# A change to a kernel

A Trainium2 kernel in Tile. Each change is traced through the code before it is run; then its result is given, and at the end why.

## The inputs

From the reference program:

~~~python
kernel_name = 'mk_adaln_d1_jaxref_r4_e0b12a'
_drawn_inputs = setup_inputs
def setup_inputs(seed: int=0):
    np.random.seed(seed)
    _w = jnp.asarray
    def _L0_attn_setup():
        import jax, jax.numpy as jnp
        import numpy as np
        key = jax.random.key(seed)
        k1, k2, k3 = jax.random.split(key, 3)
        N, S, D = (8, 512, 256)
        x = jax.random.normal(k1, (N, S, D), dtype=jnp.float32)
        std = np.sqrt(2.0 / D).astype(np.float32)
        w_lhs = jax.random.normal(k2, (1, 1, D), dtype=jnp.float32) * std
        w_rhs = jax.random.normal(k3, (1, 1, D), dtype=jnp.float32) * std
        return {'x': x, 'w_lhs': w_lhs, 'w_rhs': w_rhs}
    _L0_attn_in = _L0_attn_setup()
    def _L0_ffn_setup():
        import jax, jax.numpy as jnp
        import numpy as np
        HIDDEN = 256
        INTER = 1024
        key = jax.random.key(seed)
        k1, k2, k3, k4, k5 = jax.random.split(key, 5)
        hidden_states = jax.random.normal(k1, (4, 512, HIDDEN), dtype=jnp.float32)
        W1 = jax.random.normal(k2, (HIDDEN, INTER), dtype=jnp.float32) * (1.0 / np.sqrt(HIDDEN))
        b1 = jax.random.normal(k3, (INTER,), dtype=jnp.float32) * 0.02
        W2 = jax.random.normal(k4, (INTER, HIDDEN), dtype=jnp.float32) * (1.0 / np.sqrt(INTER))
        b2 = jax.random.normal(k5, (HIDDEN,), dtype=jnp.float32) * 0.02
        return {'hidden_states': hidden_states, 'W1': W1, 'b1': b1, 'W2': W2, 'b2': b2}
    _L0_ffn_in = _L0_ffn_setup()
    _L0_c = _w((lambda *s: np.random.randn(*s).astype(np.float32) * 0.05)(8, 256))
    _L0_wmod = _w((lambda *s: np.random.randn(*s).astype(np.float32) * 0.05)(256, 6 * 256) * 256 ** (-0.5))
    _d = {'L0_attn_x': _L0_attn_in['x'], 'L0_attn_w_lhs': _L0_attn_in['w_lhs'], 'L0_attn_w_rhs': _L0_attn_in['w_rhs'], 'L0_ffn_W1': _L0_ffn_in['W1'], 'L0_ffn_b1': _L0_ffn_in['b1'], 'L0_ffn_W2': _L0_ffn_in['W2'], 'L0_ffn_b2': _L0_ffn_in['b2'], 'L0_c': _L0_c, 'L0_wmod': _L0_wmod}
    _x0 = _d['L0_attn_x']
    _d['L0_attn_x'] = jax.random.normal(jax.random.fold_in(jax.random.key(seed), 1), (8, 1024, 256), dtype=_x0.dtype)
    del _x0
    return _d
def setup_inputs(seed=0):
    import zlib
    import numpy as np
    out = dict(_drawn_inputs(seed))
    spreads = {}
    factors = {'L0_attn_w_lhs': 8.0, 'L0_attn_w_rhs': 8.0, 'L0_ffn_b1': 8.0, 'L0_ffn_b2': 8.0}
    for name, (base, spread) in spreads.items():
        noise = np.random.default_rng([zlib.crc32(name.encode()), seed]).standard_normal(out[name].shape)
        drawn = base * np.exp(spread * noise) if base else spread * noise
        out[name] = jnp.asarray(drawn.astype(out[name].dtype))
    for name, factor in factors.items():
        out[name] = (out[name] * factor).astype(out[name].dtype)
    return out
~~~

## The kernel

This version passes the check below.

~~~python
from contextlib import ExitStack
import concourse.bass as bass
import concourse.tile as tile
from concourse import bass_isa, mybir
from concourse.bass import ds, ts
from concourse.masks import make_identity
from concourse._compat import with_exitstack
F32 = mybir.dt.float32
F32R = mybir.dt.float32r
AF = mybir.ActivationFunctionType
ALU = mybir.AluOpType
AX = mybir.AxisListType
PSUM = bass.MemoryType.PSUM
P = 128
EPS = 1e-5
GATE_MIN = 0.25
@with_exitstack
def adaln_block_kernel(
    ctx: ExitStack,
    tc: tile.TileContext,
    x: bass.AP,
    w_lhs: bass.AP,
    w_rhs: bass.AP,
    W1: bass.AP,
    b1: bass.AP,
    W2: bass.AP,
    b2: bass.AP,
    c: bass.AP,
    wmod: bass.AP,
    out: bass.AP,
):
    nc = tc.nc
    B, S, D = x.shape
    INTER = W1.shape[1]
    ND = D // P
    NI = INTER // P
    H = 512
    NH = S // H
    TH = H // P
    NT = S // P
    G = B * NH
    HW = D + 2
    const = ctx.enter_context(tc.tile_pool(name="const", bufs=1))
    sb = ctx.enter_context(tc.tile_pool(name="sb", bufs=2))
    ps = ctx.enter_context(tc.tile_pool(name="ps", bufs=2, space=PSUM))
    dram = ctx.enter_context(tc.tile_pool(name="dram", bufs=1, space=bass.MemoryType.DRAM))
    def bank(tag, name, bufs):
        return ps.tile([P, H], F32, tag=tag, name=name, bufs=bufs)
    def acc_bank(name):
        return bank("acc", name, 4)
    def tr_bank(name):
        return bank("tr", name, 2)
    def s_tile(name):
        return sb.tile([P, H], F32, tag="s", name=name, bufs=12)
    def row_tile(name):
        return sb.tile([P, D], F32, tag="row", name=name, bufs=4)
    c_sb = row_tile("c_sb")[:B]
    nc.sync.dma_start(out=c_sb, in_=c)
    NV = NI + 2 * ND
    vecs = const.tile([NV, P], F32, name="vecs")
    nc.scalar.dma_start(out=vecs[0:NI, :], in_=b1.rearrange("(k p) -> k p", p=P))
    nc.scalar.dma_start(
        out=vecs[NI : NI + ND, :], in_=w_lhs.rearrange("a b (k p) -> (a b k) p", p=P)
    )
    nc.scalar.dma_start(
        out=vecs[NI + ND : NV, :], in_=w_rhs.rearrange("a b (k p) -> (a b k) p", p=P)
    )
    wm = {}
    def load_wm(n, eng):
        for k in range(ND):
            wm[k, n] = s_tile(f"wm_{k}_{n}")
            eng.dma_start(out=wm[k, n], in_=wmod[ts(k, P), ts(n, H)])
    load_wm(0, nc.sync)
    xl_t = {}
    def load_x(b, g):
        t = sb.tile([P, TH, D], F32, tag="xl", name=f"xl_{b}_{g}", bufs=4)
        nc.sync.dma_start(
            out=t, in_=x[b, ds(g * H, H), :].rearrange("(t p) d -> p t d", p=P)
        )
        xl_t[b, g] = t
    load_x(0, 0)
    load_x(0, 1)
    w1_t, w2_t = {}, {}
    def load_w1():
        for k in range(ND):
            for j in range(INTER // H):
                t = sb.tile([P, H], F32, tag=f"f{'hl'[j]}", name=f"w1s_{k}_{j}", bufs=3)
                nc.sync.dma_start(out=t, in_=W1[ts(k, P), ts(j, H)])
                w1_t[k, j] = t
    def load_w2():
        for j in range(2):
            t = sb.tile([P, NI // 2, D], F32, tag="xl", name=f"w2s_{j}", bufs=4)
            nc.sync.dma_start(
                out=t,
                in_=W2[ds(j * INTER // 2, INTER // 2), :].rearrange("(i p) d -> p i d", p=P),
            )
            w2_t[j] = t
    load_w1()
    load_wm(1, nc.sync)
    load_wm(2, nc.sync)
    b2_sb = row_tile("b2_sb")[:B]
    nc.sync.dma_start(out=b2_sb, in_=b2.partition_broadcast(B))
    load_w2()
    ident = const.tile([P, P], F32, name="ident")
    make_identity(nc, ident)
    neghalf = const.tile([P, TH], F32, name="neghalf")
    nc.gpsimd.memset(neghalf, -0.5)
    pt = tr_bank("pt_c")
    for k in range(ND):
        nc.tensor.transpose(pt[:, ts(k, B)], c_sb[:, ts(k, P)], ident[:B, :B])
    nc.tensor.transpose(pt[:, ds(ND * B, NV)], vecs, ident[:NV, :NV])
    scT = const.tile([P, ND, B], F32, name="scT")
    cT, sT = pt[:, : ND * B], scT.rearrange("p k b -> p (k b)")
    nc.scalar.activation(sT, cT, AF.Exp, scale=-1.0)
    nc.vector.tensor_scalar(sT, sT, 1.0, None, ALU.add)
    nc.vector.reciprocal(sT, sT)
    nc.vector.tensor_tensor(sT, cT, sT, ALU.mult)
    cols = const.tile([P, NV], F32, name="cols")
    nc.vector.tensor_copy(cols, pt[:, ds(ND * B, NV)])
    b1_col = lambda i: cols[:, i : i + 1]
    wl_col = lambda k: cols[:, NI + k : NI + k + 1]
    wr_col = lambda k: cols[:, NI + ND + k : NI + ND + k + 1]
    colmod = const.tile([P, 2 * 2 * ND, B], F32, name="colmod")
    def mod_cols(which):
        pc = tr_bank(f"pmc_{which}")
        for j in range(2):
            for k2 in range(ND):
                at = (3 * which + j) * D + k2 * P
                for k in range(ND):
                    nc.tensor.matmul(
                        pc[:, ts(j * ND + k2, B)],
                        lhsT=wm[k, at // H][:, ds(at % H, P)],
                        rhs=scT[:, k, :],
                        start=(k == 0),
                        stop=(k == ND - 1),
                    )
        v = lambda j: colmod[:, ds((2 * which + j) * ND, ND), :].rearrange("p k b -> p (k b)")
        nc.vector.tensor_copy(v(0), pc[:, : ND * B])
        nc.vector.tensor_scalar(v(1), pc[:, ds(ND * B, ND * B)], 1.0, None, ALU.add)
    def shift_col(which, k, b):
        return colmod[:, 2 * which * ND + k, b : b + 1]
    def scale_col(which, k, b):
        return colmod[:, (2 * which + 1) * ND + k, b : b + 1]
    rows_d = dram.tile([4, B, D], F32, name="rows_d")
    mod_t = {}
    def mod_rows(s0, n):
        pm = acc_bank(f"pm_{s0}")[:B, : n * D]
        at = s0 * D
        for k in range(ND):
            nc.tensor.matmul(
                pm, lhsT=scT[:, k, :], rhs=wm[k, at // H][:, ds(at % H, n * D)],
                start=(k == 0), stop=(k == ND - 1),
            )
        for j in range(n):
            m = sb.tile([P, D], F32, tag="x2", name=f"mod_{s0 + j}", bufs=9)[:B]
            nc.scalar.copy(m, pm[:, ts(j, D)])
            mod_t[s0 + j] = m
    def gate(s):
        v = mod_t[s]
        sign = row_tile(f"sign_{s}")[:B]
        nc.vector.tensor_scalar(sign, v, 0.0, 2.0, ALU.is_ge, ALU.mult)
        nc.vector.tensor_scalar(sign, sign, -1.0, None, ALU.add)
        nc.vector.scalar_tensor_tensor(v, v, -1.0, v, ALU.mult, ALU.max)
        nc.vector.scalar_tensor_tensor(v, v, GATE_MIN, sign, ALU.max, ALU.mult)
    def store_rows():
        sa, ca, ga, gb = (mod_t[s] for s in (0, 1, 2, 5))
        nc.gpsimd.tensor_scalar(ca, ca, 1.0, None, ALU.add)
        nc.gpsimd.tensor_tensor(ca, ca, ga, ALU.mult)
        nc.sync.dma_start(out=rows_d[0], in_=ca)
        nc.gpsimd.tensor_tensor(sa, sa, ga, ALU.mult)
        nc.sync.dma_start(out=rows_d[1], in_=sa)
        nc.sync.dma_start(out=rows_d[2], in_=gb)
        nc.gpsimd.tensor_tensor(b2_sb, b2_sb, gb, ALU.mult)
        nc.sync.dma_start(out=rows_d[3], in_=b2_sb)
    rows_t = {}
    GATE_A, SHIFT_A, GATE_B, BIAS_B = range(4)
    def load_rows(b):
        for s in range(4):
            t = sb.tile([P, D], F32, tag=f"r{s}", name=f"r{s}_{b}", bufs=2)
            nc.sync.dma_start(out=t, in_=rows_d[s, b : b + 1].partition_broadcast(P))
            rows_t[b, s] = t
    w1h = const.tile([P, ND, INTER], F32R, name="w1h")
    w1l = const.tile([P, ND, INTER], F32R, name="w1l")
    w2h = const.tile([P, NI, D], F32R, name="w2h")
    w2l = const.tile([P, NI, D], F32R, name="w2l")
    def split(hi, lo, src, eng=nc.vector):
        nc.scalar.copy(hi, src)
        eng.tensor_tensor(lo, src, hi.bitcast(F32), ALU.subtract)
    def split_w1():
        for j in range(INTER // H):
            for k in range(ND):
                split(w1h[:, k, ts(j, H)], w1l[:, k, ts(j, H)], w1_t[k, j], nc.gpsimd)
    def split_w2():
        flat = lambda v: v.rearrange("p i d -> p (i d)")
        for j in range(NI // 2):
            sl = lambda w: flat(w[:, ts(j, 2), :])
            src = flat(w2_t[j // 2][:, ts(j % 2, 2), :])
            split(sl(w2h), sl(w2l), src, nc.gpsimd)
    def norm_stats(mv, src, name):
        st = sb.tile([P, nc.vector.BN_STATS_DIM], F32, tag="st", name=f"st_{name}", bufs=4)
        nc.vector.bn_stats(st, src)
        nc.vector.bn_aggr(mv, st)
    def rstd_of(r, var, n):
        nc.vector.tensor_scalar(r, var, EPS, None, ALU.add)
        nc.gpsimd.tensor_tensor(r, r, neghalf[:, :n], ALU.pow)
    hh = [const.tile([P, HW], F32R, name=f"hh_{t}") for t in range(NT)]
    hl = [const.tile([P, D], F32R, name=f"hl_{t}") for t in range(NT)]
    for t in range(NT):
        nc.gpsimd.memset(hh[t][:, D:HW].bitcast(F32), 1.0)
    T_t, st_t = {}, {}
    def ln1_stats(b, g, tiles=range(TH)):
        if (b, g) not in st_t:
            mv = sb.tile([P, TH, 2], F32, tag="mva", name=f"mva_{b}_{g}")
            r = sb.tile([P, TH], F32, tag="ra", name=f"ra_{b}_{g}")
            st_t[b, g] = (mv, r)
        for t in tiles:
            norm_stats(st_t[b, g][0][:, t, :], xl_t[b, g][:, t, :], f"a{b}_{g}_{t}")
    def ln1_rstd(b, g):
        mv, r = st_t[b, g]
        rstd_of(r, mv[:, :, 1], TH)
    def ln1_apply(b, g, t):
        mv, r = st_t[b, g]
        v = xl_t[b, g][:, t, :]
        nc.vector.tensor_scalar(
            v, v, mv[:, t, 0:1], r[:, t : t + 1], ALU.subtract, ALU.mult
        )
    def transpose_h(b, g, k):
        h = xl_t[b, g]
        if k == 0:
            for n in ("lh", "ll", "rh", "rl"):
                T_t[n, b, g] = sb.tile(
                    [P, ND, H], F32R, tag=f"{n}{g}", name=f"{n}_{b}_{g}", bufs=1
                )
        pt = tr_bank(f"pth_{b}_{g}_{k}")
        for t in range(TH):
            nc.tensor.transpose(pt[:, ts(t, P)], h[:, t, ts(k, P)], ident)
        nc.scalar.activation(
            pt, pt, AF.Identity, bias=shift_col(0, k, b), scale=scale_col(0, k, b)
        )
        for n, w in (("l", wl_col(k)), ("r", wr_col(k))):
            nc.scalar.activation(T_t[n + "h", b, g][:, k, :], pt, AF.Copy, scale=w)
        T_t[b, g, k] = pt
    def transpose_h_low(b, g, k):
        pt = T_t[b, g, k]
        for n, w in (("l", wl_col(k)), ("r", wr_col(k))):
            hi, lo = T_t[n + "h", b, g][:, k, :], T_t[n + "l", b, g][:, k, :]
            nc.vector.scalar_tensor_tensor(
                lo, pt, w, hi.bitcast(F32), ALU.mult, ALU.subtract
            )
    def split_h(b, t):
        src = xl_t[b, t // TH][:, t % TH, :]
        split(hh[t][:, :D], hl[t], src, nc.gpsimd)
    S_t, M_t = {}, {}
    LOWEST = -3.4028234663852886e38
    zeros = const.tile([P, H], F32, name="zeros")
    nc.gpsimd.memset(zeros, 0.0)
    def put(b, g, j, c0, src, part):
        n = src.shape[1]
        if (b, g, j) not in S_t:
            S_t[b, g, j] = s_tile(f"s_{b}_{g}_{j}")
        if b not in M_t:
            M_t[b] = sb.tile([P, NT, 3], F32, tag="m", name=f"m_{b}", bufs=2)
            nc.gpsimd.memset(M_t[b], LOWEST)
        nc.vector.tensor_tensor_reduce(
            S_t[b, g, j][:, ds(c0, n)], src, zeros[:, :n], 1.0, LOWEST,
            ALU.add, ALU.max, M_t[b][:, j, part : part + 1],
        )
    def score_rows(b, gt, i, gs, c0):
        pa = acc_bank(f"ps_{b}_{gt}_{i}_{gs}")
        o = pa[:, c0:H]
        n = 0
        for k in range(ND):
            for wn, mn in (("rh", "lh"), ("rh", "ll"), ("rl", "lh")):
                nc.tensor.matmul(
                    o,
                    lhsT=T_t[wn, b, gt][:, k, ts(i, P)],
                    rhs=T_t[mn, b, gs][:, k, c0:H],
                    start=(n == 0),
                    stop=(n == 3 * ND - 1),
                )
                n += 1
        return o
    def mirror(bank_of, name, src, c0, n, dst, part):
        pt = bank_of(f"{name}_{c0}")
        for q in range(n):
            nc.tensor.transpose(pt[:, ts(q, P)], S_t[src[q]][:, ts(c0, P)], ident)
        put(*dst, 0, pt[:, : n * P], part)
    def scores(b, g):
        base = g * TH
        def direct(gt, i, c0):
            put(b, g, gt * TH + i, c0, score_rows(b, gt, i, g, c0), 0 if gt == g else 2)
        D_ = [lambda i=i: direct(g, i, min(i, TH - 2) * P) for i in range(TH)]
        diag = [(b, g, base + q) for q in range(TH)]
        M_ = [
            lambda i=i: mirror(
                tr_bank, f"pts_{b}_{g}", diag, i, min(i, TH - 2), (b, g, base + i), 1
            )
            for i in range(1, TH)
        ]
        if g == 1:
            return D_, M_, [], []
        E_ = [lambda i=i: direct(1, i, 0) for i in range(TH)]
        below = [(b, 0, TH + q) for q in range(TH)]
        Z_ = [
            lambda i=i: mirror(acc_bank, f"ptq_{b}", below, i, TH, (b, 1, i), 2)
            for i in range(TH)
        ]
        return D_, M_, E_, Z_
    def column_max(b, g):
        mc = sb.tile([P, TH], F32, tag="mc", name=f"mc_{b}_{g}", bufs=2)
        nc.vector.tensor_reduce(mc, M_t[b][:, ts(g, TH), :], AX.X, ALU.max)
        M_t[b, g, "c"] = mc
    def spread_max(b, g):
        mc = M_t[b, g, "c"]
        pt = tr_bank(f"ptm_{b}_{g}")
        for i in range(TH):
            nc.tensor.transpose(
                pt[:, ts(i, P)], mc[:, i : i + 1].broadcast_to([P, P]), ident
            )
        mb = sb.tile([P, H], F32, tag="mb", name=f"mb_{b}_{g}", bufs=1)
        nc.scalar.copy(mb, pt)
        M_t[b, g, "all"] = mb
    P_t = {}
    def shift(b, g, j, eng=nc.gpsimd):
        s = S_t[b, g, j]
        eng.tensor_tensor(s, s, M_t[b, g, "all"], ALU.subtract)
    def expo(b, g, j):
        e = acc_bank(f"e_{b}_{g}_{j}")
        nc.scalar.activation(e, S_t[b, g, j], AF.Exp)
        ph = sb.tile([P, H], F32R, tag="ph", name=f"ph_{b}_{g}_{j}", bufs=NT)
        pl = sb.tile([P, H], F32R, tag="pl", name=f"pl_{b}_{g}_{j}", bufs=NT)
        split(ph, pl, e)
        P_t[b, g, j] = (ph, pl)
    x2_t, xr_t, h2_t = {}, {}, {}
    def load_xr(b, g, i):
        t = sb.tile([P, D], F32, tag="xr", name=f"xr_{b}_{g}_{i}", bufs=4)
        nc.sync.dma_start(out=t, in_=x[b, ds((g * TH + i) * P, P), :])
        xr_t[b, g, i] = t
    def shift_x(b, g, i):
        t = xr_t[b, g, i]
        nc.gpsimd.tensor_tensor(t, t, rows_t[b, SHIFT_A], ALU.add)
    def attend_part(b, g, i, j):
        ph, pl = P_t[b, g, j]
        for n, (w, m, wd) in enumerate(((ph, hh, HW), (ph, hl, D), (pl, hh, HW))):
            nc.tensor.matmul(
                x2_t[b, g, i, "o"][:, :wd],
                lhsT=w[:, ts(i, P)],
                rhs=m[j][:, :wd],
                start=(j == 0 and n == 0),
                stop=(j == NT - 1 and n == 2),
            )
    def attend(b, g, i):
        x2_t[b, g, i, "o"] = acc_bank(f"po_{b}_{g}_{i}")
        for j in range(NT):
            attend_part(b, g, i, j)
    def residual(b, g, i):
        po = x2_t[b, g, i, "o"]
        x2 = sb.tile([P, D], F32, tag="x2", name=f"x2_{b}_{g}_{i}", bufs=9)
        mv = sb.tile([P, 2], F32, tag="mvb", name=f"mvb_{b}_{g}_{i}", bufs=4)
        r = sb.tile([P, 1], F32, tag="rb", name=f"rb_{b}_{g}_{i}", bufs=4)
        x2_t[b, g, i] = x2
        st_t[b, g, i] = (mv, r)
        rl = sb.tile([P, 1], F32, tag="rl", name=f"rl_{b}_{g}_{i}", bufs=4)
        nc.vector.reciprocal(rl, po[:, D : D + 1])
        nc.vector.scalar_tensor_tensor(
            x2, po[:, :D], rl, rows_t[b, GATE_A], ALU.mult, ALU.mult
        )
        nc.vector.tensor_tensor(x2, x2, xr_t[b, g, i], ALU.add)
        norm_stats(mv, x2, f"b{b}_{g}_{i}")
        rstd_of(r, mv[:, 1:2], 1)
    def ln2_apply(b, g, i):
        mv, r = st_t[b, g, i]
        xn = row_tile(f"xn_{b}_{g}_{i}")
        st_t[b, g, i, "x"] = xn
        nc.vector.tensor_scalar(
            xn, x2_t[b, g, i], mv[:, 0:1], r, ALU.subtract, ALU.mult
        )
    def ln2_transpose(b, g, i):
        if i == 0:
            h2_t[b, g] = tuple(
                sb.tile([P, ND, H], F32R, tag=f"h2{n}", name=f"h2{n}_{b}_{g}", bufs=1)
                for n in "hl"
            )
        xn = st_t[b, g, i, "x"]
        pt = tr_bank(f"ptx_{b}_{g}_{i}")[:, :D]
        for k in range(ND):
            nc.tensor.transpose(pt[:, ts(k, P)], xn[:, ts(k, P)], ident)
        for k in range(ND):
            v = pt[:, ts(k, P)]
            nc.scalar.activation(
                v, v, AF.Identity, bias=shift_col(1, k, b), scale=scale_col(1, k, b)
            )
        hi, lo = (h2[:, :, ts(i, P)] for h2 in h2_t[b, g])
        src = pt.rearrange("p (k s) -> p k s", k=ND)
        nc.scalar.copy(hi, src)
        h2_t[b, g, i] = lambda: nc.vector.tensor_tensor(lo, src, hi.bitcast(F32), ALU.subtract)
    def bias_x2(b, g, i):
        x2 = x2_t[b, g, i]
        nc.gpsimd.tensor_tensor(x2, x2, rows_t[b, BIAS_B], ALU.add)
    f_t, y_t = {}, {}
    def up(b, g, i):
        hi, lo = h2_t[b, g]
        pf = acc_bank(f"pf_{b}_{g}_{i}")
        n = 0
        for k in range(ND):
            for w, m in ((w1h, hi), (w1h, lo), (w1l, hi)):
                nc.tensor.matmul(
                    pf, lhsT=w[:, k, ts(i, P)], rhs=m[:, k, :],
                    start=(n == 0), stop=(n == 3 * ND - 1),
                )
                n += 1
        fh = sb.tile([P, H], F32R, tag="fh", name=f"fh_{b}_{g}_{i}", bufs=3)
        fl = sb.tile([P, H], F32R, tag="fl", name=f"fl_{b}_{g}_{i}", bufs=3)
        f_t[b, g, i] = (fh, fl)
        return pf
    def activate(b, g, i, pf, on_dve=False):
        fh, fl = f_t[b, g, i]
        if on_dve:
            nc.vector.tensor_scalar(pf, pf, b1_col(i), 0.0, ALU.add, ALU.max)
        else:
            nc.scalar.activation(pf, pf, AF.Relu, bias=b1_col(i))
        split(fh, fl, pf)
    def down(b, g, i, tiles=range(TH)):
        if (b, g) not in y_t:
            y_t[b, g] = [bank("y", f"py_{b}_{g}_{t}", 2) for t in range(TH // 2)]
        fh, fl = f_t[b, g, i]
        for t in tiles:
            for n, (w, m) in enumerate(((fh, w2h), (fh, w2l), (fl, w2h))):
                nc.tensor.matmul(
                    y_t[b, g][t // 2][:, ts(t % 2, D)],
                    lhsT=w[:, ts(t, P)],
                    rhs=m[:, i, :],
                    start=(i == 0 and n == 0 and t % 2 == 0),
                    stop=(i == NI - 1 and n == 2),
                    skip_group_check=True,
                )
    fin_t = {}
    def finish_gate(b, g, t):
        y = row_tile(f"y_{b}_{g}_{t}")
        fin_t[b, g, t] = y
        nc.vector.tensor_tensor(
            y, y_t[b, g][t // 2][:, ts(t % 2, D)], rows_t[b, GATE_B], ALU.mult
        )
    def finish_add(b, g, t, eng=nc.gpsimd):
        x2 = x2_t[b, g, t]
        eng.tensor_tensor(x2, x2, fin_t[b, g, t], ALU.add)
        nc.sync.dma_start(out=out[b, ds((g * TH + t) * P, P), :], in_=x2)
    LAG = 2
    KEEP = 2
    SUBS = {0: (0, 1), 1: (2,), 2: (3, 4), 3: (5,), 4: (6, 7)}
    DVE_RELU = ()
    EXPS = {1: (0,), 2: (1,), 3: (2,), 4: (3, 4), 5: (5,), 6: (6,), 7: (7,)}
    def run(*steps):
        for f in steps:
            f()
    def score_phase(two, ln, kept, extra):
        T_ = lambda i: ln2_transpose(*ln, i)
        L_ = lambda i: h2_t[(*ln, i)]()
        K_ = [lambda i=i, t=t: down(*kept, i, (t,)) for i in range(NI - KEEP, NI) for t in range(TH)]
        if not kept:
            K_ = [lambda: None] * (KEEP * TH)
        if not two:
            ln2_apply(*ln, TH - 1)
            run(*K_[:2])
            T_(TH - 2)
            L_(TH - 2)
            run(*K_[2:])
            T_(TH - 1)
            L_(TH - 1)
            return
        D_, M_, E_, Z_ = scores(*two)
        X_ = extra + [lambda: None] * (12 - len(extra))
        D_[0]()
        ln2_apply(*ln, TH - 1)
        D_[1]()
        T_(TH - 2)
        D_[2]()
        L_(TH - 2)
        D_[3]()
        if E_:
            E_[0]()
            run(*X_[:2])
            for i in range(3):
                run(M_[i], E_[i + 1], *X_[2 + 2 * i : 4 + 2 * i])
            T_(TH - 1)
            L_(TH - 1)
            for i in range(TH):
                run(Z_[i])
            column_max(*two)
            run(*X_[8:])
            run(*K_[:5])
            spread_max(*two)
            run(*K_[5:])
        else:
            run(K_[0], K_[1], M_[0], K_[2], M_[1], K_[3], M_[2])
            column_max(*two)
            T_(TH - 1)
            L_(TH - 1)
            run(*K_[4:7])
            spread_max(*two)
            run(*X_)
            run(*K_[7:])
    ln1_stats(0, 0)
    ln1_rstd(0, 0)
    mod_cols(0)
    split_w1()
    for t in range(TH):
        ln1_apply(0, 0, t)
    ln1_stats(0, 1)
    ln1_rstd(0, 1)
    for k in range(ND):
        transpose_h(0, 0, k)
        transpose_h_low(0, 0, k)
    mod_rows(0, 2)
    mod_rows(2, 1)
    mod_rows(5, 1)
    mod_cols(1)
    split_w2()
    D_, M_, E_, Z_ = scores(0, 0)
    for t in range(TH):
        ln1_apply(0, 1, t)
    run(*D_)
    for k in range(ND):
        transpose_h(0, 1, k)
        transpose_h_low(0, 1, k)
    for t in range(NT):
        split_h(0, t)
    load_x(1, 0)
    load_x(1, 1)
    for i in range(TH):
        load_xr(0, 0, i)
    run(E_[0], M_[0], E_[1])
    gate(2)
    run(M_[1], E_[2])
    gate(5)
    run(M_[2], E_[3])
    store_rows()
    load_rows(0)
    run(*Z_)
    column_max(0, 0)
    spread_max(0, 0)
    for i in range(TH):
        x2_t[0, 0, i, "o"] = acc_bank(f"po_0_0_{i}") if i < 2 else bank("y", f"po_0_0_{i}", 2)
    for j in range(NT):
        shift(0, 0, j, nc.vector if j in (0, 2, 4) else nc.gpsimd)
        expo(0, 0, j)
        ln1_stats(1, j // TH, (j % TH,))
        for i in range(TH - 1):
            attend_part(0, 0, i, j)
    for g in range(NH):
        ln1_rstd(1, g)
    for j in range(NT):
        attend_part(0, 0, TH - 1, j)
    for i in range(TH):
        shift_x(0, 0, i)
    for i in range(TH):
        residual(0, 0, i)
        if i:
            ln2_apply(0, 0, i - 1)
        if i >= 2:
            ln2_transpose(0, 0, i - 2)
            h2_t[0, 0, i - 2]()
    score_phase((0, 1), (0, 0), None, [])
    for g in range(NH):
        for t in range(TH):
            ln1_apply(1, g, t)
    prev = None
    for q in range(G):
        cur = divmod(q, NH)
        nxt = divmod(q + 1, NH) if q + 1 < G else None
        two = divmod(q + 2, NH) if q + 2 < G else None
        nb = cur[0] + 1
        first = cur[1] == 0 and nb < B
        second = cur[1] == NH - 1 and nb < B
        if second:
            load_rows(nb)
        if first and nb + 1 < B:
            load_x(nb + 1, 0)
            load_x(nb + 1, 1)
        if nxt:
            for i in range(TH):
                load_xr(*nxt, i)
        for i in range(NI):
            pf = up(*cur, i)
            if nxt:
                for j in SUBS.get(i, ()):
                    shift(*nxt, j)
                if i == 5:
                    for t in range(TH):
                        shift_x(*nxt, t)
            if prev and i < 2:
                for t in range(2 * i, 2 * i + 2):
                    finish_gate(*prev, t)
            activate(*cur, i, pf, first and i in DVE_RELU)
            if nxt:
                for j in EXPS.get(i, ()):
                    expo(*nxt, j)
            if q == 0 and i == 3:
                transpose_h(1, 0, 0)
                transpose_h_low(1, 0, 0)
            if first and i == (5 if q == 0 else 2):
                transpose_h(nb, 0, 1)
                transpose_h_low(nb, 0, 1)
            if second and nb + 1 < B:
                ln1_stats(nb + 1, i // TH, (i % TH,))
                if i % TH == TH - 1:
                    ln1_rstd(nb + 1, i // TH)
            if prev and i == 6:
                for t in range(TH):
                    finish_add(*prev, t)
            if LAG <= i < NI + LAG - KEEP:
                down(*cur, i - LAG)
        for i in range(NI - LAG, NI - KEEP):
            down(*cur, i)
        if nxt:
            for i in range(TH):
                attend(*nxt, i)
                if second and nb + 1 < B and i == 0:
                    for g in range(NH):
                        for t in range(TH):
                            ln1_apply(nb + 1, g, t)
                if first and i < ND:
                    transpose_h(nb, 1, i)
                if i >= 2:
                    ln2_transpose(*nxt, i - 2)
                residual(*nxt, i)
                if i:
                    ln2_apply(*nxt, i - 1)
                if first and i < ND:
                    transpose_h_low(nb, 1, i)
                if i >= 2:
                    h2_t[(*nxt, i - 2)]()
                bias_x2(*cur, i)
            extra = []
            if first:
                extra = [lambda t=t: split_h(nb, t) for t in range(NT)]
            if second and nb + 1 < B:
                extra = [
                    lambda: transpose_h(nb + 1, 0, 0),
                    lambda: transpose_h_low(nb + 1, 0, 0),
                ]
            score_phase(two, nxt, cur, extra)
        else:
            for i in range(NI - KEEP, NI):
                down(*cur, i)
        prev = cur
    for t in range(TH):
        bias_x2(*prev, t)
    for t in range(TH):
        finish_gate(*prev, t)
        finish_add(*prev, t, nc.vector)
_INS = [
    "L0_attn_x",
    "L0_attn_w_lhs",
    "L0_attn_w_rhs",
    "L0_ffn_W1",
    "L0_ffn_b1",
    "L0_ffn_W2",
    "L0_ffn_b2",
    "L0_c",
    "L0_wmod",
]
def kernel(**inputs):
    import numpy as _np
    import concourse.bacc as _bacc
    import concourse.tile as _tile
    from concourse import mybir as _mybir
    from concourse.bass_utils import run_bass_kernel_spmd as _run
    nc = _bacc.Bacc("TRN2", target_bir_lowering=False, num_devices=1)
    arrays, args = {}, []
    for name in _INS:
        a = _np.ascontiguousarray(inputs[name])
        arrays[f"in_{name}_dram"] = a
        args.append(
            nc.dram_tensor(
                f"in_{name}_dram", a.shape, _mybir.dt.from_np(a.dtype), kind="ExternalInput"
            ).ap()
        )
    shape = tuple(inputs["L0_attn_x"].shape)
    args.append(nc.dram_tensor("out_0_dram", shape, F32, kind="ExternalOutput").ap())
    E = _mybir.EngineType
    with _tile.TileContext(nc) as tc:
        with tc.manual_schedule(engines={E.PE, E.Activation, E.DVE, E.Pool}):
            adaln_block_kernel(tc, *args)
    r = _run(nc, [arrays], core_ids=[0])
    return r.results[0]["out_0_dram"]
~~~

## The check

Each version is built for the chip and then run in the instruction-level simulator with its race detector on. The run must end, and the outputs must be finite and agree with the reference within bounds. A version can fail by a data race, a semaphore race, a deadlock, NaN or inf, wrong values, a read of memory that it has not written, or a refusal by the build. The simulator fills memory that was never written with NaN and refuses most reads of bytes that still belong to an earlier tile. Tile gives a tile its slot at its first write; tiles of one tag take their slots in the order in which the code first writes them, while other ready work may be reordered; a deadlock over slots is found when the kernel is built. The race detector takes semaphore waits and drains, with what follows from them, as order. Queue order serves between TensorE's matmuls and transposes, except in the row-tile case below; on another engine it does not order a compute instruction's write after an earlier compute instruction's read, whatever the distance. It also counts as data races, when nothing orders them, two engines on one PSUM bank and 32-partition quadrant, reads included; two matmuls from different row tiles of one tiling mode into one bank and quadrant; and two Pool instructions in which different Q7 cores both read or both write the same 16 partitions, the cores being counted from each operand's start partition. A wait on an engine's compute instruction covers its earlier compute instructions. Most reads of SBUF or PSUM bytes last written under another tensor's name are refused, padding included.

## Change 1, to the kernel above

~~~diff
--- before.py
+++ after.py
@@ -503,32 +503,32 @@
     ln1_stats(0, 0)
     ln1_rstd(0, 0)
     mod_cols(0)
-    split_w1()
     for t in range(TH):
         ln1_apply(0, 0, t)
     ln1_stats(0, 1)
     ln1_rstd(0, 1)
+    split_w1()
     for k in range(ND):
         transpose_h(0, 0, k)
         transpose_h_low(0, 0, k)
-    mod_rows(0, 2)
-    mod_rows(2, 1)
-    mod_rows(5, 1)
-    mod_cols(1)
+        for t in range(2 * k, 2 * k + 2):
+            ln1_apply(0, 1, t)
     split_w2()
     D_, M_, E_, Z_ = scores(0, 0)
-    for t in range(TH):
-        ln1_apply(0, 1, t)
-    run(*D_)
+    run(*D_[:2])
     for k in range(ND):
         transpose_h(0, 1, k)
         transpose_h_low(0, 1, k)
+        D_[2 + k]()
     for t in range(NT):
         split_h(0, t)
     load_x(1, 0)
     load_x(1, 1)
     for i in range(TH):
         load_xr(0, 0, i)
+    mod_rows(0, 2)
+    mod_rows(2, 1)
+    mod_rows(5, 1)
     run(E_[0], M_[0], E_[1])
     gate(2)
     run(M_[1], E_[2])
@@ -539,10 +539,14 @@
     run(*Z_)
     column_max(0, 0)
     spread_max(0, 0)
+    mod_cols(1)
     for i in range(TH):
         x2_t[0, 0, i, "o"] = acc_bank(f"po_0_0_{i}") if i < 2 else bank("y", f"po_0_0_{i}", 2)
     for j in range(NT):
         shift(0, 0, j, nc.vector if j in (0, 2, 4) else nc.gpsimd)
+    for i in range(TH):
+        shift_x(0, 0, i)
+    for j in range(NT):
         expo(0, 0, j)
         ln1_stats(1, j // TH, (j % TH,))
         for i in range(TH - 1):
@@ -551,8 +555,6 @@
         ln1_rstd(1, g)
     for j in range(NT):
         attend_part(0, 0, TH - 1, j)
-    for i in range(TH):
-        shift_x(0, 0, i)
     for i in range(TH):
         residual(0, 0, i)
         if i:
~~~

### Trace

1. The hunks in order.
 - `split_w1()` moves below `ln1_rstd(0, 1)`: tags `fh`/`fl`, `w1h`, `w1l`.
 - The `ln1_apply(0, 1, t)` calls move into the first `transpose_h` loop: `xl_t[0,1]`.
 - `D_` is cut in two: `D_[0]`, `D_[1]`, then one after each `transpose_h(0, 1, k)`. Tags `acc`, `tr`, `s`.
 - The three `mod_rows` move to just before `E_[0]`: `acc`, `x2`, reads of `wm` (tag `s`).
 - `mod_cols(1)` moves below `spread_max(0, 0)`: a `tr` bank, `colmod`, reads of `wm` (tag `s`).
 - `shift_x(0, 0, i)` moves between all eight `shift` calls and the `expo` loop: `xr`, Pool.

2. Does the `split_w1` move starve a slot? `w1s_k_j` takes two of three slots in each of `fh` and `fl`. The next user of those tags is `up`, far below. Outside `split_w1`, `w1h` and `w1l` are also first read in `up`. Closed.

3. Does each `ln1_apply(0, 1, t)` still precede its readers? k=0 gives t=0,1 and k=1 gives t=2,3. `ln1_rstd(0, 1)` is above the loop, and `transpose_h(0, 1, 0)` comes after it. Closed.

4. Split `D_`: `D_[i]` reads only `T_t[..., 0, 0]`, both k, complete before it. `transpose_h(0, 1, k)` takes a `tr` bank; `D_` takes `acc` banks that the `put` calls on DVE free. `M_[0]` reads `S_t[0,0,0]`, already written. Closed.

5. `mod_rows` before `E_[0]`: `gate(2)` reads `mod_t[2]` and `gate(5)` reads `mod_t[5]`, both written by then; `store_rows` follows. The three `pm` banks are freed by `nc.scalar.copy`. Closed for values. Slots of tag `s` need a count, since `wm` now lives longer.

6. Tag `s`, `bufs=12`. First writes run: `wm_0_0`, `wm_1_0`, `wm_0_1`, `wm_1_1`, `wm_0_2`, `wm_1_2` (6). `D_[0..3]` write `s_0_0_0` to `s_0_0_3` (10). `E_[0]`, `E_[1]` write `s_0_0_4`, `s_0_0_5` through `put(b, g, gt * TH + i, ...)` with gt=1 (12, full). `E_[2]` needs a 13th tile and `E_[3]` a 14th. Who frees them? `wm_0_0` and `wm_1_0` are read by `mod_cols(0)` (columns 0 to 511) and `mod_rows(0, 2)`, both earlier. These two place, so `E_` closes.

7. Next, `Z_[0]` calls `put` with destination `(0, 1, 0)`, which makes `s_0_1_0`, the 15th tile. Which of the twelve can be free? Eight hold `s_0_0_0..7`, to be read by `shift(0, 0, j)` and `expo(0, 0, j)` after `spread_max`. Four hold `wm[k, 1]` and `wm[k, 2]`. `mod_cols(1)` computes `at = (3 * which + j) * D + k2 * P` = 768, 896, 1024, 1152, so `at // H` = 1, 1, 2, 2 for k=0,1. All four are still to be read by `mod_cols(1)`. No slot is free until either those matmuls or the `shift`/`expo` of some `s_0_0_j` are done.

8. Can `mod_cols(1)` run ahead of the `put` of `Z_[0]`? It stands after `spread_max(0, 0)` on PE, an engine named in `manual_schedule`. Even were PE free to reorder, `pmc_1` is a `tr` tile and follows `ptm_0_0` in first-write order. `ptm_0_0` is written by transposes of `mc`, made by `column_max(0, 0)`.

9. Does `column_max(0, 0)` need the `Z_` results in truth, or only by queue position? It reads `M_t[b][:, ts(g, TH), :]`, columns 0..3, all three parts. `Z_[i]` writes `M_t[b][:, j, part : part + 1]` with j=i, part=2. So it reads exactly what the four `Z_` puts write. The chain is: `put` for `s_0_1_0` waits for a `wm` slot; that slot waits for `mod_cols(1)`; that waits for `ptm_0_0`; that waits for `column_max(0, 0)`; that waits for the `put`. The other release, `shift(0, 0, j)`, reads `M_t[b, g, "all"]`, which `spread_max` makes, so it is on the same cycle.

10. Could the `acc` banks or another tag break the cycle? `Z_[0..3]` can fill four `acc` banks on PE, but that yields no `s` slot. The old order had `mod_cols(1)` before `scores(0, 0)`, so all six `wm` slots were free: 12 for `s_0_0_0..7` and `s_0_1_0..3`, exactly full.

11. Remaining place: `shift_x` reads `rows_t[0, SHIFT_A]` and `xr_t`, both loaded above, and `residual` follows it. It closes, as does `colmod` for `ln2_transpose`, which is later.

12. Weighing: steps 2 to 6 and 11 leave nothing. Steps 7 to 9 form a slot cycle that holds on every schedule: 8 score tiles plus 4 `wm` tiles fill 12 slots, and the thirteenth live tile is needed before any can be released. The forecast is a deadlock over tag `s`, found while the kernel is built.

Verdict before the run: it deadlocks (chance of passing: 3 in 100).

### Result

The version deadlocked.

~~~text
DeadlockException: Deadlock detected!
Tile xr_0_1_0_819 (needed by I-820, InstDMACopy from kernel.py::337) is waiting for a slot of tag 'xr' of pool 'sb' (bufs=4); all of that tag's slots are held by xr_0_0_0_327, xr_0_0_1_329, xr_0_0_2_331, xr_0_0_3_333.
Tile xl_3_0_2043 (needed by I-2044, InstDMACopy from kernel.py::77) is waiting for a slot of tag 'xl' of pool 'sb' (bufs=4); all of that tag's slots are held by xl_1_0_323, xl_1_1_325, xl_2_0_815, xl_2_1_817.
Tile s_0_1_0_430 (needed by I-431, InstCustomDveAnt from kernel.py::264) is waiting for a slot of tag 's' of pool 'sb' (bufs=12); all of that tag's slots are held by s_0_0_0_252, s_0_0_1_263, s_0_0_2_286, s_0_0_3_305, s_0_0_4_359, s_0_0_5_371, s_0_0_6_389, s_0_0_7_407, wm_0_1_90, wm_0_2_94, wm_1_1_92, wm_1_2_96.
Tile r0_2_2687 (needed by I-2688, InstDMACopy from kernel.py::180) is waiting for a slot of tag 'r0' of pool 'sb' (bufs=2); all of that tag's slots are held by r0_0_417, r0_1_1457.
Tile r1_2_2689 (needed by I-2690, InstDMACopy from kernel.py::180) is waiting for a slot of tag 'r1' of pool 'sb' (bufs=2); all of that tag's slots are held by r1_0_419, r1_1_1459.
Tile r2_2_2691 (needed by I-2692, InstDMACopy from kernel.py::180) is waiting for a slot of tag 'r2' of pool 'sb' (bufs=2); all of that tag's slots are held by r2_0_421, r2_1_1461.
Tile r3_2_2693 (needed by I-2694, InstDMACopy from kernel.py::180) is waiting for a slot of tag 'r3' of pool 'sb' (bufs=2); all of that tag's slots are held by r3_0_423, r3_1_1463.
If the tiles on a line above must be live at the same time, raise bufs= for their tag or give some of them another tag.
  line 684, in kernel: with _tile.TileContext(nc) as tc:
~~~

## Trying a fix

Steps 7 to 9 found it: `s_0_1_0_430` waits while tag `s`, `bufs=12`, holds `s_0_0_0_252` to `s_0_0_7_407` and `wm_0_1_90`, `wm_1_1_92`, `wm_0_2_94`, `wm_1_2_96`. The repair must issue `mod_cols(1)` before `run(*Z_)`, whose four tiles then fit; it stays after `scores`.

~~~diff
--- before.py
+++ after.py
@@ -537,8 +537,8 @@
     store_rows()
     load_rows(0)
+    mod_cols(1)
     run(*Z_)
     column_max(0, 0)
     spread_max(0, 0)
-    mod_cols(1)
     for i in range(TH):
         x2_t[0, 0, i, "o"] = acc_bank(f"po_0_0_{i}") if i < 2 else bank("y", f"po_0_0_{i}", 2)
~~~

`mod_cols(1)` now needs only loaded weights, `scT` and a `tr` bank that the `M_` puts free, so its matmuls release four `s` slots before `Z_` claims four: eight plus four is twelve. The remaining risk is a second fault in the moved `mod_rows`, `split_w1` or `shift_x`, hidden by the build failure. Their producers precede their readers and the other tags keep their tile order or have room, so a pass is likely. Chance of passing: 92 in 100.

The patched version passed the check.

The run confirms that the patch cures the fault, without restoring the old place before `scores(0, 0)`; the patched version was not run on a chip. It gives up only the place of `mod_cols(1)` behind `spread_max(0, 0)`. "The repair must issue `mod_cols(1)` before `run(*Z_)`" is too strong: the message also offers a larger `bufs=` or another tag. No run tested the other hunks alone.

## Why change 1 failed

The deciding rule is that a tile takes a slot at its first write and holds it through its last use. It comes from the check's description of slots and from the holders that the message prints. Before the change, `mod_cols(1)` stood ahead of `scores(0, 0)`, so the last reads of `wm` waited for no score tile.

On a chip. The build stops while the instructions are being ordered, so no program exists and nothing reaches a chip.

The trace in hindsight. The forecast of a deadlock was right. Steps 6 to 9 decided it: the first-write count, the `wm` tiles still owed a read, and the chain back to the `put`. The message bears out step 12's count of 8 plus 4, and the patched version passed, so the check found no second fault behind the first.

Step 9 overstates one point: "reads exactly what the four `Z_` puts write". `column_max(0, 0)` reads 4 columns of 3 parts, 12 values per partition; the `Z_` puts write 4 of them. The dependency stands.

To carry over. When a change delays the last reader of tiles that share a tag with later tiles, count the tag's live tiles at each new first write, and check whether that delayed reader now stands behind work that needs the blocked tile.
